# A change to a kernel

A Trainium2 kernel in raw Bass. Each change is traced through the code before it is run; then its result is given, and at the end why.

## The inputs

From the reference program:

~~~python
kernel_name = 'mk_cond_seq_d2_seqx_r2_331cf4'
~~~

The reference program's inputs, by name, type and shape:

~~~text
x: float32 [4, 1024, 512]
cond_1024: float32 [4, 512]
L0_cond_ln_g: float32 [512]
L0_cond_ln_b: float32 [512]
L0_cond_Wg: float32 [512, 512]
L0_cond_bg: float32 [512]
L0_cond_Wb: float32 [512, 512]
L0_cond_bb: float32 [512]
L0_cond_Wqkv: float32 [1536, 512]
L0_cond_bqkv: float32 [1536]
L0_cond_Wp: float32 [512, 512]
L0_cond_bp: float32 [512]
L0_cond_W1: float32 [2048, 512]
L0_cond_b1: float32 [2048]
L0_cond_W2: float32 [512, 2048]
L0_cond_b2: float32 [512]
L1_cond_g1: float32 [512]
L1_cond_w_ada1: float32 [1024, 512]
L1_cond_b_ada1: float32 [1024]
L1_cond_w_qkv: float32 [1536, 512]
L1_cond_b_qkv: float32 [1536]
L1_cond_w_proj: float32 [512, 512]
L1_cond_b_proj: float32 [512]
L1_cond_g2: float32 [512]
L1_cond_w_ada2: float32 [1024, 512]
L1_cond_b_ada2: float32 [1024]
L1_cond_w_fc1: float32 [2048, 512]
L1_cond_b_fc1: float32 [2048]
L1_cond_w_fc2: float32 [512, 2048]
L1_cond_b_fc2: float32 [512]
~~~

## The kernel

This version passes the check below. Parts that the changes do not touch are left out, as marked.

~~~python
from contextlib import ExitStack
from itertools import islice
import concourse.bass as bass
from concourse import mybir
FP32, BF16, F32R = mybir.dt.float32, mybir.dt.bfloat16, mybir.dt.float32r
ALU = mybir.AluOpType
ACT = mybir.ActivationFunctionType
AX = mybir.AxisListType
P = 128
B, T, D = 4, 1024, 512
H, HD = 16, 32
FF = 2048
TT = T // P
KC = D // P
FC = FF // P
HALF = 512
# ... lines 17 to 21 left out
MAGIC = 12582912.0
# ... lines 23 to 56 left out
def prepare(nc, ins, mods, wq, dws):
    ctx, sems = ExitStack(), Semaphores(nc)
    with ctx:
        sb = lambda n, s, d: ctx.enter_context(nc.sbuf_tensor(n, s, d))
# ... lines 61 to 79 left out
        ps = ctx.enter_context(nc.psum_tensor("p_ps", [P, 8, HALF], FP32))
# ... lines 81 to 85 left out
        s_rnd, s_tern, s_cT, s_cqT = sem("p_rnd"), sem("p_tern"), sem("p_cTps"), sem("p_cqT_ok")
        s_emb, s_v, s_cq, s_mout, s_mod = sem("p_emb"), sem("p_v"), sem("p_cq_ok"), sem("p_mout"), sem("p_mod_ok")
        of = [[g for g, piece in enumerate(PIECES) if piece[0] == i] for i in range(len(TERNARY))]
# ... lines 89 to 91 left out
        with nc.Block() as block:
# ... lines 93 to 119 left out
            def _(pe):
                pe.wait_ge(s_small, 16 * 10)
                pe.wait_ge(s_wgb, 32)
                for i in range(2):
                    for k in range(KC):
                        mm = pe.matmul(ps[0:B, i, :], cT[:, k, :], wgb[:, i, k, :], start=k == 0, stop=k == KC - 1)
# ... lines 126 to 128 left out
                for k in range(KC):
                    mm = pe.transpose(ps[:, 2, k * B:(k + 1) * B], cq[:, k * P:(k + 1) * P], ident4[:, :])
                mm.then_inc(s_cT, 1)
                pe.wait_ge(s_one, 1)
                for i in range(len(TERNARY)):
# ... lines 134 to 137 left out
                    for g in of[i]:
                        pe.wait_ge(s_sumA if g % 2 else s_sumD, g // 2 + 1)
                        mm = pe.matmul(total(i), ones[:, :], part[:, g:g + 1], start=g == of[i][0], stop=g == of[i][-1])
                    mm.then_inc(s_tot, 1)
                    if 1 <= i <= 2:
                        pe.wait_ge(s_cqT, 1)
                        for j in range(2):
                            for g in of[i - 1]:
                                pe.wait_ge(s_tern, g + 1)
                                _, a, k, n = PIECES[g]
                                for m in range(k):
                                    mm = pe.matmul(ps[0:B, 2 + 2 * i + j, :], cqT[:, a + m, :],
# ... lines 150 to 229 left out
class Attention:
# ... lines 231 to 240 left out
        sb = lambda n, s, d: ctx.enter_context(nc.sbuf_tensor(name + n, s, d))
        sem = lambda n: sems.new(name + n)
        self.nc, self.scale, self.out_scale, self.ident = nc, scale, out_scale, ident
# ... lines 244 to 268 left out
        self.s_mt = sem("mt")
# ... lines 270 to 367 left out
    def run_pool(self, pool, b):
        self.value(pool, 0, H * b, 0)
        def head(i, k, N, ok, steps):
# ... lines 371 to 377 left out
    def max_chunk(self, pe, N, j, c, round_):
# ... lines 379 to 382 left out
        pe.matmul(self.mx[c % 2], self.q[j][0:96, t * P:(t + 1) * P],
                  self.k[j][0:96, half * HALF:(half + 1) * HALF], start=True, stop=True).then_inc(self.s_mx, 1)
# ... lines 385 to 387 left out
    def scores(self, pe, N, j, s, round_):
# ... lines 389 to 392 left out
        for r in range(2):
            kt = 2 * i + r
            mm = pe.matmul(self.st[:, 2 * (s % 2) + r, :], self.k[j][:, kt * P:(kt + 1) * P],
                           self.q[j][:, u * HALF:(u + 1) * HALF], start=True, stop=True)
        mm.then_inc(self.s_st, 1)
# ... lines 398 to 411 left out
    def out_transpose(self, pe, U, u):
        pe.wait_ge(self.s_ots, U + 1 + 1)
        for t in range(4):
            for c in range(P // HD):
                mm = pe.matmul(self.ot[u][HD * c:HD * (c + 1), t * (HD + 1):(t + 1) * (HD + 1)],
                               self.ots[:, u, t * P + HD * c:t * P + HD * (c + 1)], self.fold[:, :], start=True, stop=True)
        mm.then_inc(self.s_otr, 1)
# ... lines 419 to 421 left out
    def run_pe(self, pe, b):
        def head(i, k, N, ok, steps):
            for s in range(steps):
# ... lines 425 to 451 left out
    def exp(self, act, k, N, s):
        S = STEPS * N + s
        act.wait_ge(self.s_st, S + 1 + self.ST_CREDIT)
        act.wait_ge(self.s_pv, self.ROUNDS * (2 * N + s // 4 - 2) + (2 * (s % 4) + 1) // 3 + 1 + self.PV_CREDIT)
        act.activation(self.p[:, s % self.NP, :], self.st[:, 2 * (s % 2):2 * (s % 2) + 2, :].rearrange("p a n -> p (a n)"),
                       ACT.Exp, scale=self.scale).then_inc(self.s_exp, 1)
    def m_row(self, act, N, j, u):
        act.wait_ge(self.s_mt, N + 2)
        act.activation(self.mrow[j][:, :], self.mt_ps[u], ACT.Copy).then_inc(self.s_mrow, 1)
    def out_copy(self, act, U, u):
        act.wait_ge(self.s_pv, self.ROUNDS * (U + 1) + self.PV_CREDIT)
        act.wait_ge(self.s_otr, U + 1)
        act.activation(self.ots[:, u, :], self.ot[u], ACT.Copy).then_inc(self.s_ots, 1)
    def run_act(self, act, b):
        def head(i, k, N, ok, steps):
            for s in range(steps):
# ... lines 468 to 474 left out
    def reduce_chunk(self, dve, N, c):
        dve.wait_ge(self.s_mx, CHUNKS * N + c + 1)
        dve.reduce_max(self.mxs[:, c:c + 1], self.mx[c % 2], axis=AX.X).then_inc(self.s_mxr, 1)
    def m_parts(self, dve, N):
        dve.wait_ge(self.s_mxr, CHUNKS * (N + 1) + 2)
        m = self.mxs[:, :].rearrange("p (t h) -> p t h", h=2)
        dve.tensor_reduce(self.mp[:, :, 0], m, AX.X, ALU.max, negate=True).then_inc(self.s_neg, 1)
        dve.tensor_reduce(self.mp[:, :, 1].bitcast(F32R), m, AX.X, ALU.max).then_inc(self.s_neg, 1)
        dve.wait_ge(self.s_mt, N + 1)
        dve.tensor_reduce(self.mh[:, 0:TT], m, AX.X, ALU.max, negate=True).then_inc(self.s_mhi, 1)
        dve.wait_ge(self.s_neg, 2 * (N + 1))
        dve.wait_ge(self.s_mhi, N + 1)
        with self.nc.allow_low_precision(reason="what fp32r leaves of an fp32 value fits fp32r"):
            dve.tensor_reduce(self.mh[:, TT:2 * TT], self.mp[:, :, :], AX.X, ALU.add).then_inc(self.s_mlo, 1)
    def divide(self, dve, U, u, n):
# ... lines 490 to 493 left out
        dve.scalar_tensor_tensor(self.tok[:, 4 * u:4 * u + 4, bass.ds(n * HD, HD)], o[:, :, 0:HD], self.out_scale,
                                 self.rec[:, u, :].rearrange("p (t a) -> p t a", a=1).broadcast_to([P, 4, HD]),
                                 ALU.mult, ALU.mult).then_inc(self.s_o, 1)
# ... lines 497 to 501 left out
    def run_dve(self, dve, b, spare):
        def head(i, k, N, ok, steps):
            for s in range(steps):
# ... lines 505 to 515 left out
def layer0(nc, ins, mod, x_in, x_out, ss1, ident, ps):
    ctx, sems = ExitStack(), Semaphores(nc)
    with ctx:
        sb = lambda n, s, d: ctx.enter_context(nc.sbuf_tensor("a_" + n, s, d))
# ... lines 520 to 525 left out
        hT = sb("hT", [P, KC * T], FP32)
        hT_f = hT[:, :].rearrange("p (k t) -> p k t", k=KC)
        tok = hT[:, :].rearrange("p (t d) -> p t d", t=TT)
# ... lines 529 to 539 left out
        rs = [sb(f"rs{i}", [P, TT], FP32) for i in range(2)]
# ... lines 541 to 566 left out
        with nc.Block() as block:
            @block.sync
            def _(sp):
                def front(b):
                    sp.dma_start(xn, x_in[bass.ds(b * T, T), :].rearrange("(t p) d -> p t d", p=P)).then_inc(s_x, 16)
                    for i in range(2):
                        with nc.allow_non_contiguous_dma(reason="512 values a batch"):
                            sp.dma_start(mod_p[:, i, :], mod[bass.ds(b, 1), i, :].rearrange("a (k p) -> p (a k)", p=P)).then_inc(s_mod, 16)
# ... lines 575 to 579 left out
                def batch(b, last):
                    def late():
                        if not last:
                            front(b + 1)
                        sp.dma_start(h1, x_in[bass.ds(b * T, T), :].rearrange("(t p) d -> p t d", p=P)).then_inc(s_res, 16)
                        sp.dma_start(wp, ins["wpT"].rearrange("(k p) n -> p k n", p=P)).then_inc(s_late, 16)
                        sp.dma_start(mod_r.rearrange("p i d -> p (i d)"),
                                     mod[bass.ds(b, 1), :, :].rearrange("a i d -> a (i d)").broadcast_to([P, 2 * D])).then_inc(s_late, 16)
# ... lines 588 to 590 left out
                    for t in range(TT):
                        sp.wait_ge(s_x1, TT * b + t + 1 + 1)
                        sp.dma_start(x_out[bass.ds(b * T + t * P, P), :], h1[:, t, :]).then_inc(s_store, 16)
# ... lines 594 to 597 left out
            def _(pool):
                att.setup_pool(pool)
                def batch(b, last):
# ... lines 601 to 603 left out
                    for t in range(TT):
                        pool.wait_ge(s_zt, TT * b + t + 1)
                        pool.tensor_tensor(h1[:, t, :], h1[:, t, :], mod_r[:, 1, :], ALU.add).then_inc(s_hb, 1)
                batches(pool, lambda b: None, batch)
            @block.tensor
            def _(pe):
                def front(b, prior):
                    for n, (c, k) in enumerate(HALVES):
# ... lines 612 to 615 left out
                        for i in range(4):
                            mm = pe.transpose(ps[:, n, i * P:(i + 1) * P], xn[:, 4 * c + i, k * P:(k + 1) * P], ident)
                        mm.then_inc(s_tr, 1)
# ... lines 619 to 623 left out
                def batch(b, last):
                    for v in range(2 * UN + TT):
# ... lines 626 to 633 left out
                        for k in range(KC):
                            if v < 2 * UN:
                                m, c = UNITS[v]
                                lhs, rhs = w[:, k, m * P:(m + 1) * P], hT_f[:, k, c * HALF:(c + 1) * HALF]
# ... lines 638 to 640 left out
                            mm = pe.matmul(ps[:, bank(v), :], lhs, rhs, start=k == 0, stop=k == KC - 1)
                        mm.then_inc(s_qk if v < 2 * UN else s_vp, 1)
# ... lines 643 to 649 left out
                    for n, (c, k) in enumerate(HALVES):
                        for i in range(4):
                            mm = pe.transpose(ps[:, n, i * P:(i + 1) * P], tok[:, 4 * c + i, k * P:(k + 1) * P], ident)
                        mm.then_inc(s_op, 1)
# ... lines 654 to 656 left out
                    for t in range(TT):
                        for k in range(KC):
                            mm = pe.matmul(ps[:, t, :], oT[:, k, t * P:(t + 1) * P], wp[:, k, :],
                                           start=k == 0, stop=k == KC - 1)
                        mm.then_inc(s_y, 1)
# ... lines 662 to 665 left out
            def _(act):
                def roots(b):
                    act.wait_ge(s_var, b + 1)
                    act.activation(sd[0][:, :], mv[0][:, :, 1], ACT.Sqrt, bias=LN_EPS).then_inc(s_sd, 1)
                def modulate(b):
                    act.wait_ge(s_mod, 32 * (b + 1))
                    for n, (c, k) in enumerate(HALVES):
                        if k % 2 == 0:
                            act.wait_ge(s_tr, UN * b + n + 1)
                            act.activation(hT_f[:, k, c * HALF:(c + 1) * HALF], ps[:, n, :], ACT.Identity,
                                           bias=mod_p[:, 1, k:k + 1], scale=mod_p[:, 0, k:k + 1]).then_inc(s_trA, 1)
# ... lines 677 to 681 left out
                def batch(b, last):
                    for v, (m, c) in enumerate(UNITS):
# ... lines 684 to 688 left out
                        act.activation(hi[:, m % KC, c * HALF:(c + 1) * HALF], ps[:, bank(v), :], ACT.Identity,
                                       bias=bqk[:, m:m + 1]).then_inc(s_hi, 1)
                    att.m_row(act, H * b, 0, 1)
                    att.run_act(act, b)
                    for n, (c, k) in enumerate(HALVES):
                        if k % 2 == 0:
                            act.wait_ge(s_op, UN * b + n + 1)
                            act.activation(oT[:, k, c * HALF:(c + 1) * HALF], ps[:, n, :], ACT.Copy).then_inc(s_opA, 1)
                    if not last:
                        roots(b + 1)
                    for t in range(TT):
                        act.wait_ge(s_var1, TT * b + t + 1)
                        act.activation(sd[1][:, t:t + 1], mv[1][:, t, 1:2], ACT.Sqrt, bias=LN_EPS).then_inc(s_sd1, 1)
                    if not last:
                        modulate(b + 1)
                    for t in range(TT):
                        act.wait_ge(s_x1, TT * b + t + 1 + 1)
                        act.activation(xv[:, t, :], h1[:, t, :], ACT.Square, accum_out=ss1[:, bass.ds(TT * b + t, 1)]).then_inc(s_ss, 1)
# ... lines 707 to 710 left out
            def _(dve):
# ... lines 712 to 721 left out
                def normalize(ch, b):
                    dve.wait_ge(s_sd, b + 1)
                    dve.wait_ge(s_var, b + 1)
                    ch.mark(dve.reciprocal(rs[0][:, :], sd[0][:, :]))
                    ch.wait()
                    for t in range(TT):
                        dve.tensor_scalar(xn[:, t, :], xn[:, t, :], mv[0][:, t, 0:1], rs[0][:, t:t + 1],
                                          ALU.subtract, ALU.mult).then_inc(s_z, 1)
                    ch.close()
                def modulate(b):
                    dve.wait_ge(s_mod, 32 * (b + 1))
                    for n, (c, k) in enumerate(HALVES):
                        if k % 2 == 1:
                            dve.wait_ge(s_tr, UN * b + n + 1)
                            dve.tensor_scalar(hT_f[:, k, c * HALF:(c + 1) * HALF], ps[:, n, :],
                                              mod_p[:, 0, k:k + 1], mod_p[:, 1, k:k + 1], ALU.mult, ALU.add).then_inc(s_trD, 1)
# ... lines 738 to 748 left out
                def batch(b, last):
                    for v in range(2 * UN + TT):
                        if v < 2 * UN:
# ... lines 752 to 754 left out
                            cols = slice(c * HALF, (c + 1) * HALF)
                            dve.scalar_tensor_tensor(lo[:, m % KC, cols], ps[:, bank(v), :], bqk[:, m:m + 1],
                                                     hi[:, m % KC, cols], ALU.add, ALU.subtract).then_inc(s_lo, 1)
                        else:
# ... lines 759 to 761 left out
                            dve.tensor_tensor(xv[:, t, :], ps[:, bank(v), :], bv[:, :], ALU.add).then_inc(s_val, 1)
# ... lines 763 to 765 left out
                    def spare(i):
# ... lines 767 to 771 left out
                        if i < TT:
                            dve.tensor_tensor(h1[:, i, :], h1[:, i, :], bp, ALU.add).then_inc(s_xb, 1)
# ... lines 774 to 778 left out
                    for n, (c, k) in enumerate(HALVES):
                        if k % 2 == 1:
                            dve.wait_ge(s_op, UN * b + n + 1)
                            dve.tensor_copy(oT[:, k, c * HALF:(c + 1) * HALF], ps[:, n, :]).then_inc(s_opD, 1)
# ... lines 783 to 785 left out
                    for t in range(TT + 2):
                        if t == TT and not last:
                            modulate(b + 1)
                        if t < TT:
                            dve.wait_ge(s_y, TT * b + t + 1)
                            dve.wait_ge(s_xb, TT * b + t + 1)
                            dve.tensor_tensor(h1[:, t, :], ps[:, t, :], h1[:, t, :], ALU.add).then_inc(s_h1, 1)
                        if 1 <= t <= TT:
                            dve.wait_ge(s_sd1, TT * b + t)
                            cht.mark(dve.reciprocal(rs[1][:, t - 1:t], sd[1][:, t - 1:t]))
                        if t >= 2:
                            cht.mark(dve.tensor_tensor(xv[:, t - 2, :], xv[:, t - 2, :], mod_r[:, 0, :], ALU.mult))
# ... lines 798 to 803 left out
                        if 1 <= t <= TT:
                            dve.wait_ge(s_var1, TT * b + t)
                            dve.tensor_scalar(xv[:, t - 1, :], h1[:, t - 1, :], mv[1][:, t - 1, 0:1], rs[1][:, t - 1:t],
                                              ALU.subtract, ALU.mult).then_inc(s_zt, 1)
                        if t >= 2:
                            dve.wait_ge(s_hb, TT * b + t - 1)
                            dve.tensor_tensor(h1[:, t - 2, :], h1[:, t - 2, :], xv[:, t - 2, :], ALU.add).then_inc(s_x1, 1)
# ... lines 811 to 815 left out
def layer1a(nc, ins, mod, wq, dws, x_in, x_out, ss1, ss2, ident, identb, ps):
    ctx, sems = ExitStack(), Semaphores(nc)
    with ctx:
        sb = lambda n, s, d: ctx.enter_context(nc.sbuf_tensor("b_" + n, s, d))
# ... lines 820 to 830 left out
        rs = sb("rs", [P, B * TT], FP32)
# ... lines 832 to 838 left out
        xq = late[2][:, 0:2 * T].bitcast(BF16).rearrange("p (t d) -> p t d", t=TT)
        xq = [xq[:, t, :] for t in range(TT)]
# ... lines 841 to 848 left out
        s_rnd = [sem(f"rnd{i}") for i in range(2)]
        s_q = [sem(f"q{i}") for i in range(2)]
# ... lines 851 to 853 left out
        KINDS = {"X": (KC, sem("xt"), sem("xtc")),
# ... lines 855 to 862 left out
        xqT = att.p[:, 2:4, :].rearrange("p a n -> p (a n)").bitcast(BF16).rearrange("p (k t) -> p k t", k=KC)
# ... lines 864 to 866 left out
        def parts(v):
            m, c = UNITS[v]
            return [x[:, m % KC, c * HALF:(c + 1) * HALF] for x in (stage[0:2] if m < KC else stage[2:4])]
        def products(nxt, tail):
            kinds = {"X": KC, "R": 2, "QK": UN, "V": TT} if nxt else {}
            kinds |= {"T": KC, "Y": TT} if tail else {}
            left = {kind: iter(range(n)) for kind, n in kinds.items()}
            order = [(kind, n) for kind, take in (("X", KC), ("R", 2), ("QK", 10), ("T", KC), ("QK", 2), ("Y", TT),
# ... lines 875 to 890 left out
        with nc.Block() as block:
            @block.sync
            def _(sp):
                def front(b):
                    sp.dma_start(xn, x_in[bass.ds(b * T, T), :].rearrange("(t p) d -> p t d", p=P)).then_inc(s_x, 16)
                    sp.dma_start(mod_r[:, :, :].rearrange("p i d -> p (i d)"),
                                 mod[bass.ds(b, 1), :, :].rearrange("a i d -> a (i d)").broadcast_to([P, 2 * D])).then_inc(s_mod, 16)
                def attend(b, last):
# ... lines 899 to 904 left out
                    sp.dma_start(xv[:, :, :], x_in[bass.ds(b * T, T), :].rearrange("(t p) d -> p t d", p=P)).then_inc(s_res, 16)
                def work(order, nxt, tail):
                    if nxt is not None:
                        att.first_loads(sp, nxt)
                    if tail is not None:
                        for t in range(TT):
                            sp.wait_ge(s_x2, TT * tail + t + 1)
                            sp.dma_start(x_out[bass.ds(tail * T + t * P, P), :], xv[:, t, :]).then_inc(s_store, 16)
# ... lines 913 to 920 left out
            def _(pool):
# ... lines 922 to 924 left out
                def work(order, nxt, tail):
                    if tail is not None:
                        pool.wait_ge(s_late, 16 * (tail + 1))
                        pool.wait_ge(s_res, 16 * (tail + 1))
                        for t in range(TT):
                            pool.tensor_tensor(xv[:, t, :], xv[:, t, :], bp, ALU.add).then_inc(s_xb, 1)
                    if nxt is not None:
                        for v in range(OWN, UN):
                            pool.wait_ge(s_whole, (UN - OWN) * nxt + v - OWN + 1)
                            hi, lo = parts(v)
                            pool.tensor_tensor(lo, qf[:, v % 4, :], hi.bitcast(FP32), ALU.subtract).then_inc(s_lo, 1)
# ... lines 936 to 941 left out
            def _(pe):
# ... lines 943 to 951 left out
                def work(order, nxt, tail):
                    for kind, n, bank, before, part in order:
# ... lines 954 to 956 left out
                        if kind in "XT":
                            i, src = (0, xq) if kind == "X" else (1, tokq)
                            for t in range(TT):
                                if n == 0:
                                    pe.wait_ge(s_q[i], TT * (tail if i else nxt) + t + 1)
                                mm = pe.transpose(out.bitcast(BF16)[:, t * P:(t + 1) * P], src[t][:, n * P:(n + 1) * P], identb)
                        elif kind == "R":
                            pe.wait_ge(s_dg, nxt + 1)
                            mm = pe.matmul(out, ones[:, :], diag[:, 4 * n:4 * n + 4, :], start=True, stop=True)
                        else:
                            if n == 0:
                                pe.wait_ge(KINDS["T" if kind == "Y" else "X"][2], KC * ((tail if kind == "Y" else nxt) + 1))
                            for k in range(KC):
                                if kind == "QK":
                                    m, c = UNITS[n]
                                    lhs, rhs = w[:, k, m * P:(m + 1) * P], xqT[:, k, c * HALF:(c + 1) * HALF]
                                elif kind == "V":
                                    lhs, rhs = xqT[:, k, n * P:(n + 1) * P], w[:, k, 2 * D:3 * D]
                                else:
                                    lhs, rhs = tokqT[:, k, n, :], wp[:, k, :]
                                mm = pe.matmul(out, lhs, rhs, start=k == 0, stop=k == KC - 1)
                        mm.then_inc(KINDS[kind][1], 1)
# ... lines 979 to 984 left out
            def _(act):
                act.wait_ge(s_ms, 1)
                act.activation(rs[:, :], ms[:, :], ACT.Sqrt).then_inc(s_sd, 1)
# ... lines 988 to 990 left out
                def round_(i, b, src):
                    act.wait_ge(s_sc[i], b + 1)
                    for t in range(TT):
                        act.activation(src[:, t, :], src[:, t, :], ACT.Identity, bias=MAGIC,
                                       scale=am[:, i, 3, t:t + 1]).then_inc(s_rnd[i], 1)
                def work(order, nxt, tail):
# ... lines 997 to 1001 left out
                    for kind, n, bank, before, part in order:
                        if kind == "Y":
                            act.wait_ge(s_x2, TT * tail + n + 1)
                            act.activation(tok[:, n, :], xv[:, n, :], ACT.Square, accum_out=ss2[:, bass.ds(TT * tail + n, 1)]).then_inc(s_ss, 1)
                            if (kind, n) == m_at:
                                att.m_row(act, H * nxt, 0, 1)
                        if kind not in ("X", "QK", "T"):
                            continue
                        if kind == "QK":
# ... lines 1011 to 1014 left out
                            act.activation(parts(n)[0], qf[:, n % 4, :], ACT.Identity, bias=bqk[:, m:m + 1]).then_inc(s_hi, 1)
                            if n >= OWN:
                                act.wait_ge(s_hi, UN * nxt + n + 1)
                                act.activation(qf[:, n % 4, :], qf[:, n % 4, :], ACT.Identity,
                                               bias=bqk[:, m:m + 1]).then_inc(s_whole, 1)
                            if n == 3 and tail is not None:
                                round_(1, tail, tok)
                        else:
                            act.wait_ge(KINDS[kind][1], count(kind, n, nxt, tail))
                            if kind == "X":
                                dst, src = xqT[:, n, :], ps[:, bank, :].bitcast(BF16)
                            else:
                                dst, src = tokqT[:, n, :, :], ps[:, bank, :].bitcast(BF16).rearrange("p (t c) -> p t c", t=TT)
                            act.activation(dst, src, ACT.Copy).then_inc(KINDS[kind][2], 1)
# ... lines 1029 to 1037 left out
            def _(dve):
                SC = TT + 3
                FRONT = 2 * TT + SC
                def absmax(ch, i, src, t):
                    ch.mark(dve.tensor_reduce(am[:, i, 0, t:t + 1], src[:, t, :], AX.X, ALU.max, apply_absolute_value=True))
                def scales(ch, i, i_w):
# ... lines 1044 to 1047 left out
                    ch.mark(dve.tensor_scalar(am[:, i, 4, :], am[:, i, 1, :], dws[:, i_w:i_w + 1], 1.0 / 127.0, ALU.mult, ALU.mult))
                    ch.wait()
                    dve.tensor_scalar(am[:, i, 3, :], am[:, i, 2, :], 127.0, None, ALU.mult).then_inc(s_sc[i], 1)
                def eight_bits(i, b, t, src, dst):
                    dve.wait_ge(s_rnd[i], TT * b + t + 1)
                    if i == 1 and t > 0:
                        dve.wait_ge(s_q[1], TT * b + t)
                    dve.tensor_scalar(dst[t], src[:, t, :], MAGIC, -128.0, ALU.subtract, ALU.max).then_inc(s_q[i], 1)
                def norm(ch, b, t, stage_):
                    if stage_ == 0:
                        ch.mark(dve.scalar_tensor_tensor(xn[:, t, :], xn[:, t, :], rs[:, bass.ds(TT * b + t, 1)], mod_r[:, 0, :],
                                                         ALU.mult, ALU.mult))
                    elif stage_ == 1:
                        ch.mark(dve.tensor_tensor(xn[:, t, :], xn[:, t, :], mod_r[:, 1, :], ALU.add))
                    else:
                        absmax(ch, 0, xn, t)
                def end_front(ch):
                    scales(ch, 0, W_AT["qkv"])
                    dve.tensor_tensor(diag, ident.rearrange("p (a c) -> p a c", a=1).broadcast_to([P, TT, P]),
                                      am[:, 0, 4, :].rearrange("p (t a) -> p t a", a=1).broadcast_to([P, TT, P]), ALU.mult).then_inc(s_dg, 1)
# ... lines 1068 to 1088 left out
                def work(order, nxt, tail):
# ... lines 1090 to 1092 left out
                    for t in range(TT):
                        if tail is not None:
                            absmax(ch, 1, tok, t)
                        if nxt is not None:
                            eight_bits(0, nxt, t, xn, xq)
# ... lines 1098 to 1103 left out
                    for kind, n, bank, before, part in order:
                        if kind not in "XT":
                            src = ps[:, bank, :]
                            dve.wait_ge(KINDS[kind][1], count(kind, n, nxt, tail))
                            if kind == "R":
                                ins_ = dve.tensor_copy(dqr[:, n * HALF:(n + 1) * HALF], src)
                            elif kind == "QK":
# ... lines 1111 to 1115 left out
                                ins_ = dve.tensor_tensor(qf[:, n % 4, :], src, dqr[:, c * HALF:(c + 1) * HALF], ALU.mult)
                                after = {1: [0], 2: [1], 3: [2, 3]}.get(n, [])
                            elif kind == "V":
# ... lines 1119 to 1122 left out
                                ins_ = dve.scalar_tensor_tensor(xv[:, n, :], src, am[:, 0, 4, n:n + 1], bv[:, :],
                                                                ALU.mult, ALU.add)
                            else:
                                dve.wait_ge(s_xb, TT * tail + n + 1 + 1)
                                ins_ = dve.scalar_tensor_tensor(xv[:, n, :], src, am[:, 1, 4, n:n + 1], xv[:, n, :],
                                                                ALU.mult, ALU.add)
                            ins_.then_inc(KINDS[kind][2], 1)
                            for v in after if kind == "QK" else []:
                                dve.wait_ge(s_hi, UN * nxt + v + 1)
                                hi, lo = parts(v)
                                dve.scalar_tensor_tensor(lo, qf[:, v, :], bqk[:, UNITS[v][0]:UNITS[v][0] + 1], hi,
                                                         ALU.add, ALU.subtract).then_inc(s_lo, 1)
# ... lines 1135 to 1139 left out
                dve.tensor_scalar(ms[:, :], ss1, 1.0 / D, RMS_EPS, ALU.mult, ALU.add).then_inc(s_ms, 1)
                dve.wait_ge(s_sd, 1)
                dve.reciprocal(rs[:, :], rs[:, :]).then_inc(s_rs, 1)
                dve.wait_ge(s_rs, 1)
                att.credits_dve(dve)
                ch = Chain(dve, s_vf, 0, FRONT)
                loads(0)
                for stage_ in range(3):
                    for t in range(TT):
                        norm(ch, 0, t, stage_)
                    ch.wait()
                end_front(ch)
                dve.wait_ge(s_w, 16 * 4)
                rounds(dve, attend, work)
        sems.clear()
# ... lines 1155 to 1161 stand in the diff
        sem = lambda n: sems.new("c_" + n)
        w1 = sb("w1", [P, KC, FF], BF16)
        w2 = sb("w2", [P, FC, D], BF16)
        b1 = sb("b1", [P, FF], FP32)
        b2 = sb("b2", [P, D], FP32)
        mod_r = sb("mod_r", [P, B, 2, D], FP32)
        x = sb("x", [P, N, D], FP32)
# ... lines 1169 to 1175 stand in the diff
        rs = sb("rs", [P, N], FP32)
        am = sb("am", [P, 2, 4, N], FP32)
        f1 = ps[:, 0:4, :]
        xt_ps = ps[:, 4, :].bitcast(BF16)
        ht_ps = [ps[:, 5, :].bitcast(BF16), ps[:, 6, :].bitcast(BF16)]
        f2 = ps[:, 7, :]
        col = lambda i, j, n: am[:, i, j, bass.ds(n, 1)]
        s_w1, s_w2, s_b, s_mod = sem("w1_in"), sem("w2_in"), sem("b_in"), sem("mod_in")
        s_x = [sem(f"xin{b}") for b in range(B)]
        s_ms, s_sd, s_rs = sem("ms_ok"), sem("sd"), sem("rs_ok")
        s_v = [sem(f"v_chain{i}") for i in range(2)]
        s_xn, s_xm, s_xs, s_xb = sem("xn"), sem("xm"), sem("xs"), sem("xb_ok")
        s_sc, s_rnd, s_q = ([sem(f"{a}{i}") for i in range(2)] for a in ("sc", "rnd", "q"))
        s_xt, s_xtc, s_f1, s_h, s_g = sem("xt"), sem("xtc"), sem("f1"), sem("h_ok"), sem("g")
        s_ht, s_hc, s_f2, s_o, s_st = sem("ht"), sem("hc"), sem("f2"), sem("o"), sem("store")
        CH = 3
        def steps(eng, stages, before_loop=lambda: None):
# ... lines 1193 to 1207 stand in the diff
                for b in range(B):
                    sp.dma_start(x[:, TT * b:TT * (b + 1), :],
                                 x_in[b * T:(b + 1) * T, :].rearrange("(t p) d -> p t d", p=P)).then_inc(s_x[b], 16)
                    if b == 0:
                        sp.dma_start(mod_r[:, :, :, :].rearrange("p b i d -> p (b i d)"),
                                     rows(mod.rearrange("b i d -> (b i d)"), P)).then_inc(s_mod, 16)
                        sp.dma_start(w1[:, :, :], wq["fc1"]).then_inc(s_w1, 16)
                        for dst, n in ((b2, "b_fc2"), (b1, "b_fc1")):
                            sp.dma_start(dst[:, :], rows(ins[n], P)).then_inc(s_b, 16)
                        sp.dma_start(w2[:, :, :], wq["fc2"]).then_inc(s_w2, 16)
                def store(n, r):
                    sp.wait_ge(s_o, n + 1 + 1)
                    sp.dma_start(out[bass.ds(n * P, P), :], x[:, bass.ds(n, 1), :].rearrange("p a d -> p (a d)")).then_inc(s_st, 16)
                with sp.Fori(0, N) as n:
                    store(n, 0)
                sp.wait_ge(s_st, 16 * N)
            xt = lambda n: x[:, bass.ds(n, 1), :].rearrange("p a d -> p (a d)")
            mt = lambda n, i: mod_r[:, bass.ds(n // TT, 1), i, :].rearrange("p a d -> p (a d)")
            @block.gpsimd
            def _(pool):
                pool.wait_ge(s_mod, 16)
# ... lines 1229 to 1238 stand in the diff
            @block.tensor
            def _(pe):
                pe.wait_ge(s_w1, 16)
                def x_transpose(n, r):
# ... lines 1243 to 1249 stand in the diff
                    for j in range(4):
# ... lines 1251 to 1257 stand in the diff
                    pe.wait_ge(s_q[1], n + 1)
# ... lines 1259 to 1265 stand in the diff
                    pe.wait_ge(s_o, n + 1)
# ... lines 1267 to 1275 stand in the diff
                act.activation(rs[:, :], ms[:, :], ACT.Sqrt).then_inc(s_sd, 1)
                act.sem_inc(s_xtc, 1)
                act.sem_inc(s_hc, 2)
                act.wait_ge(s_rs, 1)
                act.wait_ge(s_x[0], 16)
                def all_x():
                    for b in range(1, B):
                        act.wait_ge(s_x[b], 16)
# ... lines 1284 to 1296 stand in the diff
                        part = h[:, r, c * 2 * HALF:(c + 1) * 2 * HALF]
                        act.activation(part, part, ACT.Gelu).then_inc(s_g, 1)
                def h_round(n, r):
                    act.wait_ge(s_sc[1], n + 1)
                    act.activation(h[:, r, :], h[:, r, :], ACT.Identity, bias=MAGIC, scale=col(1, 2, n)).then_inc(s_rnd[1], 1)
# ... lines 1302 to 1308 stand in the diff
                dve.tensor_scalar(ms[:, :], ss2, 1.0 / D, RMS_EPS, ALU.mult, ALU.add).then_inc(s_ms, 1)
                dve.wait_ge(s_sd, 1)
                dve.reciprocal(rs[:, :], rs[:, :]).then_inc(s_rs, 1)
                dve.wait_ge(s_rs, 1)
                dve.wait_ge(s_mod, 16)
                dve.wait_ge(s_x[0], 16)
                dve.wait_ge(s_b, 32)
                dve.sem_inc(s_h, 2)
                dve.sem_inc(s_o, 1)
                def done(i, n, k):
                    dve.wait_ge(s_v[i], CH * n + k)
                def maximum(i):
                    def stage(n, r):
                        if i == 0:
# ... lines 1323 to 1329 stand in the diff
                    def stage(n, r):
                        done(i, n, 1)
                        dve.tensor_scalar(col(i, 1, n), col(i, 0, n), Q_EPS, 1.0 / 127.0, ALU.max, ALU.mult).then_inc(s_v[i], 1)
                    return stage
                def inverse(i):
                    def stage(n, r):
                        done(i, n, 2)
                        dve.reciprocal(col(i, 2, n), col(i, 1, n)).then_inc(s_sc[i], 1)
                    return stage
                def factor(i):
                    w_at = W_AT["fc2" if i else "fc1"]
                    def stage(n, r):
                        dve.tensor_scalar(col(i, 3, n), col(i, 1, n), dws[:, w_at:w_at + 1], None, ALU.mult).then_inc(s_v[i], 1)
# ... lines 1343 to 1353 stand in the diff
                        dve.scalar_tensor_tensor(h[:, r, cols], f1[:, 2 * c:2 * c + 2, :].rearrange("p a n -> p (a n)"),
# ... lines 1355 to 1368 stand in the diff
    with ctx:
        dram = lambda n, s, d: nc.dram_tensor(n, s, d).ap()
        mods = [dram(f"mod{i}", [B, 2, D], FP32) for i in range(3)]
        wq = {n: dram(f"wq_{n}", [P, k, c], BF16) for n, k, c in TERNARY}
        x1, x2 = dram("x1", [B * T, D], FP32), dram("x2", [B * T, D], FP32)
        ident = ctx.enter_context(nc.sbuf_tensor("ident", [P, P], FP32))
        identb = ctx.enter_context(nc.sbuf_tensor("identb", [P, P], BF16))
        dws = ctx.enter_context(nc.sbuf_tensor("dws", [P, len(TERNARY)], FP32))
        ss1 = ctx.enter_context(nc.sbuf_tensor("ss1", [P, B * TT], FP32))
        ss2 = ctx.enter_context(nc.sbuf_tensor("ss2", [P, B * TT], FP32))
        s_id = ctx.enter_context(nc.semaphore("ident_ok"))
        with nc.Block() as block:
# ... lines 1381 to 1384 left out
            def _(dve):
                dve.wait_ge(s_id, 2)
                dve.tensor_copy(identb[:, :], ident[:, :]).then_inc(s_id, 1)
                dve.wait_ge(s_id, 3)
        prepare(nc, ins, mods, wq, dws)
        ps = ctx.enter_context(nc.psum_tensor("ps", [P, 8, HALF], FP32))
        layer0(nc, ins, mods[0], x_in, x1, ss1[:, :], ident[:, :], ps)
        layer1a(nc, ins, mods[1], wq, dws, x1, x2, ss1[:, :], ss2[:, :], ident[:, :], identb[:, :], ps)
        layer1b(nc, ins, mods[2], wq, dws, x2, x_out, ss2[:, :], identb[:, :], ps)
# ... lines 1394 to 1419 left out
~~~

## The check

Each version is built for the chip and then run in the instruction-level simulator with its race detector on. The run must end, and the outputs must be finite and agree with the reference within bounds. A version can fail by a data race, a semaphore race, a deadlock, NaN or inf, wrong values, a read of memory that it has not written, or a refusal by the build. The simulator fills memory that was never written with NaN and refuses most reads of bytes that still belong to an earlier tile.

## Change 1, to the kernel above

~~~diff
--- before.py
+++ after.py
@@ -1155,7 +1155,8 @@
 def layer1b(nc, ins, mod, wq, dws, x_in, out, ss2, identb, ps):
     N = B * TT
     FIRST, AHEAD = -5, 5
-    LOOPS = (N - 1 - AHEAD) // 2
+    UNROLL = 4
+    LOOPS = (N - 1 - AHEAD) // UNROLL
     ctx, sems = ExitStack(), Semaphores(nc)
     with ctx:
         sb = lambda n, s, d: ctx.enter_context(nc.sbuf_tensor("c_" + n, s, d))
@@ -1169,7 +1170,7 @@
         tk = sb("tk", [P, 2, D], FP32)
         xq = sb("xq", [P, 2, D], BF16)
         xqT = sb("xqT", [P, 2, KC, P], BF16)
-        h = sb("h", [P, 2, FF], FP32)
+        h = sb("h", [P, UNROLL, FF], FP32)
         hq = sb("hq", [P, 2, FF], BF16)
         hT = sb("hT", [P, 2, FC, P], BF16)
         ms = sb("ms", [P, N], FP32)
@@ -1193,15 +1194,15 @@
             def step(n, r, every):
                 for o, f in stages:
                     if every or 0 <= n + o < N:
-                        f(n + o, (r + o) % 2)
+                        f(n + o, (r + o) % UNROLL)
             for n in range(FIRST, 1):
-                step(n, n % 2, False)
+                step(n, n % UNROLL, False)
             before_loop()
             with eng.Fori(0, LOOPS) as i:
-                for r in range(2):
-                    step(2 * i + 1 + r, 1 - r, True)
-            for n in range(1 + 2 * LOOPS, N + 1):
-                step(n, n % 2, False)
+                for r in range(UNROLL):
+                    step(UNROLL * i + 1 + r, (1 + r) % UNROLL, True)
+            for n in range(1 + UNROLL * LOOPS, N + 1):
+                step(n, n % UNROLL, False)
         with nc.Block() as block:
             @block.sync
             def _(sp):
@@ -1229,10 +1230,10 @@
                 pool.wait_ge(s_b, 32)
                 def modulate(n, r):
                     pool.wait_ge(s_xn, n + 1)
-                    pool.tensor_tensor(tk[:, r, :], tk[:, r, :], mt(n, 0), ALU.mult).then_inc(s_xm, 1)
+                    pool.tensor_tensor(tk[:, r % 2, :], tk[:, r % 2, :], mt(n, 0), ALU.mult).then_inc(s_xm, 1)
                 def shift(n, r):
                     pool.wait_ge(s_xm, n + 1)
-                    pool.tensor_tensor(tk[:, r, :], tk[:, r, :], mt(n, 1), ALU.add).then_inc(s_xs, 1)
+                    pool.tensor_tensor(tk[:, r % 2, :], tk[:, r % 2, :], mt(n, 1), ALU.add).then_inc(s_xs, 1)
                 def bias(n, r):
                     pool.tensor_tensor(xt(n), xt(n), b2[:, :], ALU.add).then_inc(s_xb, 1)
                 steps(pool, ((5, modulate), (5, shift), (5, bias)))
@@ -1243,7 +1244,7 @@
                     pe.wait_ge(s_q[0], n + 1)
                     pe.wait_ge(s_xtc, n + 1)
                     for k in range(KC):
-                        mm = pe.transpose(xt_ps[:, k * P:(k + 1) * P], xq[:, r, k * P:(k + 1) * P], identb)
+                        mm = pe.transpose(xt_ps[:, k * P:(k + 1) * P], xq[:, r % 2, k * P:(k + 1) * P], identb)
                     mm.then_inc(s_xt, 1)
                 def fc1(n, r):
                     pe.wait_ge(s_xtc, n + 1 + 1)
@@ -1251,7 +1252,7 @@
                         if j % 2 == 0:
                             pe.wait_ge(s_h, 2 * n + j // 2 + 1)
                         for k in range(KC):
-                            mm = pe.matmul(f1[:, j, :], xqT[:, r, k, :], w1[:, k, j * HALF:(j + 1) * HALF],
+                            mm = pe.matmul(f1[:, j, :], xqT[:, r % 2, k, :], w1[:, k, j * HALF:(j + 1) * HALF],
                                            start=k == 0, stop=k == KC - 1)
                         mm.then_inc(s_f1, 1)
                 def h_transpose(n, r):
@@ -1259,7 +1260,7 @@
                     for k in range(FC):
                         if k % 8 == 0:
                             pe.wait_ge(s_hc, 2 * n + k // 8 + 1)
-                        mm = pe.transpose(ht_ps[k // 8][:, k % 8 * P:(k % 8 + 1) * P], hq[:, r, k * P:(k + 1) * P], identb)
+                        mm = pe.transpose(ht_ps[k // 8][:, k % 8 * P:(k % 8 + 1) * P], hq[:, r % 2, k * P:(k + 1) * P], identb)
                         if k % 8 == 7:
                             mm.then_inc(s_ht, 1)
                 def fc2(n, r):
@@ -1267,9 +1268,9 @@
                     for k in range(FC):
                         if k % 8 == 0:
                             pe.wait_ge(s_hc, 2 * n + k // 8 + 1 + 2)
-                        mm = pe.matmul(f2, hT[:, r, k, :], w2[:, k, :], start=k == 0, stop=k == FC - 1)
+                        mm = pe.matmul(f2, hT[:, r % 2, k, :], w2[:, k, :], start=k == 0, stop=k == FC - 1)
                     mm.then_inc(s_f2, 1)
-                steps(pe, ((-1, fc2), (3, x_transpose), (3, fc1), (0, h_transpose)), lambda: pe.wait_ge(s_w2, 16))
+                steps(pe, ((3, x_transpose), (3, fc1), (0, h_transpose), (0, fc2)), lambda: pe.wait_ge(s_w2, 16))
             @block.scalar
             def _(act):
                 act.wait_ge(s_ms, 1)
@@ -1284,13 +1285,13 @@
                 def x_scale(n, r):
                     if not isinstance(n, int) or n >= 2:
                         act.wait_ge(s_q[0], n - 1)
-                    act.activation(tk[:, r, :], xt(n), ACT.Copy, scale=rs[:, bass.ds(n, 1)]).then_inc(s_xn, 1)
+                    act.activation(tk[:, r % 2, :], xt(n), ACT.Copy, scale=rs[:, bass.ds(n, 1)]).then_inc(s_xn, 1)
                 def x_round(n, r):
                     act.wait_ge(s_sc[0], n + 1)
-                    act.activation(tk[:, r, :], tk[:, r, :], ACT.Identity, bias=MAGIC, scale=col(0, 2, n)).then_inc(s_rnd[0], 1)
+                    act.activation(tk[:, r % 2, :], tk[:, r % 2, :], ACT.Identity, bias=MAGIC, scale=col(0, 2, n)).then_inc(s_rnd[0], 1)
                 def x_copy(n, r):
                     act.wait_ge(s_xt, n + 1)
-                    act.activation(xqT[:, r, :, :].rearrange("p k t -> p (k t)"), xt_ps[:, 0:D], ACT.Copy).then_inc(s_xtc, 1)
+                    act.activation(xqT[:, r % 2, :, :].rearrange("p k t -> p (k t)"), xt_ps[:, 0:D], ACT.Copy).then_inc(s_xtc, 1)
                 def gelu(n, r):
                     for c in range(2):
                         act.wait_ge(s_h, 2 * n + c + 1 + 2)
@@ -1302,7 +1303,7 @@
                 def h_copy(n, r):
                     for c in range(2):
                         act.wait_ge(s_ht, 2 * n + c + 1)
-                        act.activation(hT[:, r, 8 * c:8 * c + 8, :].rearrange("p k t -> p (k t)"), ht_ps[c], ACT.Copy).then_inc(s_hc, 1)
+                        act.activation(hT[:, r % 2, 8 * c:8 * c + 8, :].rearrange("p k t -> p (k t)"), ht_ps[c], ACT.Copy).then_inc(s_hc, 1)
                 steps(act, ((1, gelu), (0, h_round), (3, x_copy), (5, x_scale), (4, x_round), (0, h_copy)), all_x)
             @block.vector
             def _(dve):
@@ -1323,7 +1324,7 @@
                             dve.wait_ge(s_xs, n + 1)
                         else:
                             dve.wait_ge(s_g, 2 * n + 2)
-                        dve.tensor_reduce(col(i, 0, n), (tk if i == 0 else h)[:, r, :], AX.X, ALU.max,
+                        dve.tensor_reduce(col(i, 0, n), (tk[:, r % 2, :] if i == 0 else h[:, r, :]), AX.X, ALU.max,
                                           apply_absolute_value=True).then_inc(s_v[i], 1)
                     return stage
                 def clipped(i):
@@ -1343,11 +1344,11 @@
                     return stage
                 def x_bits(n, r):
                     dve.wait_ge(s_rnd[0], n + 1)
-                    dve.tensor_scalar(xq[:, r, :], tk[:, r, :], MAGIC, -128.0, ALU.subtract, ALU.max).then_inc(s_q[0], 1)
+                    dve.tensor_scalar(xq[:, r % 2, :], tk[:, r % 2, :], MAGIC, -128.0, ALU.subtract, ALU.max).then_inc(s_q[0], 1)
                 def hidden(n, r):
                     done(0, n, 3)
-                    if not isinstance(n, int) or n >= 2:
-                        dve.wait_ge(s_q[1], n - 1)
+                    if not isinstance(n, int) or n >= UNROLL:
+                        dve.wait_ge(s_q[1], n - UNROLL + 1)
                     for c in range(2):
                         dve.wait_ge(s_f1, 4 * n + 2 * c + 2)
                         cols = slice(c * 2 * HALF, (c + 1) * 2 * HALF)
@@ -1355,14 +1356,14 @@
                                                  col(0, 3, n), b1[:, cols], ALU.mult, ALU.add).then_inc(s_h, 1)
                 def h_bits(n, r):
                     dve.wait_ge(s_rnd[1], n + 1)
-                    dve.tensor_scalar(hq[:, r, :], h[:, r, :], MAGIC, -128.0, ALU.subtract, ALU.max).then_inc(s_q[1], 1)
+                    dve.tensor_scalar(hq[:, r % 2, :], h[:, r, :], MAGIC, -128.0, ALU.subtract, ALU.max).then_inc(s_q[1], 1)
                 def residual(n, r):
                     done(1, n, 3)
                     dve.wait_ge(s_f2, n + 1)
                     dve.wait_ge(s_xb, n + 1)
                     dve.scalar_tensor_tensor(xt(n), f2, col(1, 3, n), xt(n), ALU.mult, ALU.add).then_inc(s_o, 1)
                 steps(dve, ((0, maximum(1)), (0, clipped(1)), (4, maximum(0)), (0, inverse(1)), (4, clipped(0)), (0, factor(1)),
-                            (4, inverse(0)), (4, factor(0)), (3, x_bits), (0, h_bits), (2, hidden), (-1, residual)))
+                            (4, inverse(0)), (4, factor(0)), (3, x_bits), (2, hidden), (0, h_bits), (-1, residual)))
         sems.clear()
 def build(nc, ins, x_in, x_out):
     ctx = ExitStack()
~~~

### Trace

1. The diff, hunk by hunk.
- `UNROLL = 4`, `LOOPS = (N - 1 - AHEAD) // UNROLL`: loop trip count.
- `h` goes from 2 to 4 slots of FF fp32.
- `steps`: slot argument modulo 4, loop body of 4 steps, new tail start.
- Pool `modulate`, `shift`: `tk` slot becomes `r % 2`.
- PE: `xq`, `xqT`, `hq`, `hT` slots become `r % 2`. The stage list moves `fc2` from offset -1, first, to offset 0, last. The hook `lambda: pe.wait_ge(s_w2, 16)` is kept.
- ACT: `tk`, `xqT`, `hT` slots become `r % 2`.
- DVE: `maximum` slices `tk` by `r % 2` and `h` by `r`. `x_bits` and `h_bits` reduce their slots, `hidden` waits on `s_q[1] >= n - UNROLL + 1`, and `hidden` moves before `h_bits`.

2. Loop coverage. N = 32, so LOOPS = 26 // 4 = 6. Steps -5..0 are static, 1..24 are in the loop, and 25..32 are static. The last loop step reaches n + 5 = 29 < 32 and the first reaches n - 1 = 0, so `every=True` stays in range. At i = 0, r = 3 the step is 4 with slot 0, and 4 % 4 = 0. At i = 5, r = 3 it is step 24 with slot 0. At step -5 Python gives slot 3, and `x_scale(0)` gets (3 + 5) % 4 = 0. Each stage therefore receives item mod 4, and its `r % 2` is item mod 2. The indexing is consistent.

3. Space. `h` grows by 16 KiB. The tensors are w1 16, w2 16, b1 8, b2 2, mod_r 16, x 64, tk 4, xq 2, xqT 2, h 32, hq 8 and hT 8 KiB, which makes 178 KiB plus about 2 KiB of small ones. The Trainium skill's SBUF page gives about 208 KiB usable, so this fits.

4. Is a slot of `h` overwritten too early? `hidden(m)` writes slot m % 4, last used by item m - 4. It waits for `s_q[1] >= m - 3`, which is reached when `h_bits(m-4)` completes. For m = 4 the wait is 1; for m = 31 it is 28. `h_bits(m-4)` itself waits on `s_rnd[1]`, so the in-place rounding is over too. Items 0..3 need no wait. The four-slot ring holds.

5. Does swapping `hidden` and `h_bits` create a cycle? At DVE step n, `hidden(n+2)` needs `fc1(n+2)`, which is PE step n-1, and `h_bits(n-2)`, DVE step n-2. `h_bits(n)` needs `h_round(n)`, which sits in ACT step n behind `gelu(n+1)`. That gelu needs `hidden(n+1)`, DVE step n-1. Then `h_round(n)` needs `inverse(1)` of n, earlier in DVE step n. Nothing closes a cycle.

6. Does the moved `fc2` create a cycle? PE step n runs `x_transpose(n+3)`, `fc1(n+3)`, `h_transpose(n)`, `fc2(n)`. `fc1(n+3)` needs `x_copy(n+3)` in ACT step n and `hidden(n+2)` in DVE step n, before `h_bits`. `h_transpose(n)` needs `h_bits(n)` and `h_copy(n-1)`. `fc2(n)` waits `s_hc >= 2n + 3` and `2n + 4`, which with the credit of 2 means both halves of `h_copy(n)`, the end of ACT step n. It also waits `s_o >= n + 1`: credit 1 plus `residual(n-1)`, the last stage of DVE step n, which needs `fc2(n-1)` from PE step n-1. ACT step n's other waits are `x_bits(n+3)` and `inverse(0)` of n+4, both before `hidden(n+2)` in DVE step n. Progress is assured.

7. Two-slot buffers under the new order. `hT`: `h_copy(n)` waits on `h_transpose(n)`, which PE issues after `fc2(n-1)`; matmuls complete in program order, so `fc2(n-2)` has finished reading. `hq`: `h_bits(n)` follows `h_round(n)`, which ACT issues after `h_copy(n-1)`, whose `s_ht` wait covers `h_transpose(n-1)`. `xq`: `x_bits(n)` waits for `x_round(n)`, issued after `x_copy(n-1)` waited for its transpose. `tk` is guarded by `s_q[0] >= n - 1`. Bank 7 for `f2` is guarded by `s_o`. These close.

8. Who makes `w2` ready for PE? SP issues `sp.dma_start(w2[:, :, :], wq["fc2"]).then_inc(s_w2, 16)`. The only printed wait is the `before_loop` hook on PE. In `steps`, `for n in range(FIRST, 1): step(n, ...)` runs -5..0, and only then comes `before_loop()`. Before the change `fc2` had offset -1: at step 0 it addressed item -1 and was skipped, so `fc2(0)` ran at step 1, behind the hook. Now at step 0 the offset is 0, and `0 <= 0 < N` holds, so `fc2(0)` is issued in the prologue and reads `w2[:, k, :]` for k = 0..15 ahead of `pe.wait_ge(s_w2, 16)`.

9. Could another wait order it? The prologue waits of PE are `s_w1`, `s_q`, `s_xtc`, `s_h`, `s_hc` and `s_o`. DVE waits for `s_x[0]`, `s_mod` and `s_b`, and Pool for `s_mod` and `s_b`; none of these counts the w2 transfer. ACT's `all_x` hook waits for `s_x[1..3]`, queued after w2, but it too comes after step 0, and `h_copy(0)` is in step 0. Queue position alone gives PE no order either: the Trainium skill's DMA page says completion is not FIFO per issuing engine. The store waits on SP follow later work. So the DMA write of `w2` and sixteen PE reads are unordered.

10. Effect in time. The 2 MiB load may well have landed before `fc2(0)` starts, since step 0 lies behind five fill steps, so the values may be right. The missing order remains on every schedule, and the race detector looks for exactly that. If the load were late on a chip, stale bytes would be read.

11. Weighing. Loop bounds, slots, space, ring waits and progress all close. One fault stands: `fc2(0)` in step 0 reads `w2` before the only wait on `s_w2`. The forecast is a data race between the w2 DMA and the PE matmul.

Verdict before the run: it fails with a data race (chance of passing: 4 in 100).

### Result

The version failed with a data race.

~~~text
RaceCondition: Single-core race (core 0)
READ(c_w2) without proper synchronization with prior op WRITE(c_w2) that updates c_w2_in to 16, but this READ only waited on c_w2_in >= 0 since its last clear or decrement (224 increments before that are not counted). The prior op is SDMA packets on HWDGE queue of SP (qSPDynamicHW) engines 0,1,2,3,4,5,6,7,8,9,10,11,12,13,14,15 (#1048 on engine 0).
Prior Instruction I-18579 :  SP DMACopy out=[dt.bfloat16@c_w2_set:[[8192, 128], [1, 8192]]] in=[dt.bfloat16@wq_fc2_set:[[8192, 128], [1, 8192]]] queue=qSPDynamicHW mode=Copy oob_is_err=True cce_op=AluOpType.bypass single_packet=False ant_dge_precooked=True  update:S[c_w2_in]+=16
Current Instruction I-18894 :  PE Matmult wait:S[c_hc]>=3 out=[dt.float32@ps_set+3584:[[4096, 128], [1, 512]]] in=[dt.bfloat16@c_w2_set:[[8192, 128], [1, 512]], dt.bfloat16@c_hT_set:[[4096, 128], [1, 128]]] start_tensor_calc=True stop_tensor_calc=False tile_size=(128, 128) tile_position=(0, 0) 
~~~

## Trying a fix

Step 8 of the trace found this fault. I-18579 is SP's load of `w2`, raising `c_w2_in` by 16; I-18894 is the first matmul of `fc2(0)`, waiting only for `c_hc` >= 3, which is 2 * 0 + 0 + 1 + 2. The repair must put the `s_w2` wait ahead of that matmul.

~~~diff
--- before.py
+++ after.py
@@ -1265,4 +1265,6 @@
                             mm.then_inc(s_ht, 1)
                 def fc2(n, r):
+                    if isinstance(n, int) and n == 0:
+                        pe.wait_ge(s_w2, 16)
                     pe.wait_ge(s_o, n + 1)
                     for k in range(FC):
@@ -1271,5 +1273,5 @@
                         mm = pe.matmul(f2, hT[:, r % 2, k, :], w2[:, k, :], start=k == 0, stop=k == FC - 1)
                     mm.then_inc(s_f2, 1)
-                steps(pe, ((3, x_transpose), (3, fc1), (0, h_transpose), (0, fc2)), lambda: pe.wait_ge(s_w2, 16))
+                steps(pe, ((3, x_transpose), (3, fc1), (0, h_transpose), (0, fc2)))
             @block.scalar
             def _(act):
~~~

`fc2(0)` runs once, in static step 0, so its wait precedes every read of `w2`, those in the loop included. SP issues the load ahead of its store waits, so the new wait should not close a cycle. Space, slots and the other counts stay as they were. The remaining risk is a second fault in the four-slot ring or the new stage order, hidden until now; recounting the `h`, `hq`, `hT` and `f2` guards shows none. Chance of passing: 91 in 100.

The patched version passed the check.

The run confirms that the wait inside `fc2` for item 0 orders every PE read of `w2` behind the load, and the check met no second fault, though the patched version was not run on a chip. The patch cures the fault. The moved stage and the four slots of `h` stay; all it gives up is that `fc2(0)` may start before `w2` has landed. No other printed stage reads `w2`.

## Why change 1 failed

The message shows the rule that decides the case: a read of `w2` must be ordered, by its own engine's wait or through a chain of waits on other engines, after the DMA's increment of the semaphore to 16. The DMA page of the Trainium skill agrees that only the full increment proves the data landed. Before the change, offset -1 made step 0 skip `fc2`, so its item 0 ran at step 1, behind the hook.

On a chip. It has no such order either, so a late load would give stale weights. Whether it would be late in practice is not run.

The trace in hindsight. Step 8 decided it, and step 9 ruled out the other waits, including ACT's `all_x`. Recounted: 26 // 4 = 6 loop trips over steps 1 to 24, 178 KiB of large tensors, ring waits of 1 at item 4 and 28 at item 31, and `s_hc` targets 3 and 4 for item 0. Step 10's remark that the values may still be right stays open, since the run stopped at the race. The close of the moved `fc2` and of `hT` in steps 6 and 7 is supported by the patched version, which keeps that stage list. It also keeps the wait of step 4, `n - UNROLL + 1`, and the swap of `hidden` and `h_bits` of step 5, so its pass supports both.

To carry over. When a stage's offset in a software pipeline changes, recompute, for each load that the stage reads, the step at which its first item that reads that load runs, and check that the one-time wait for the load, such as one in a hook after the prologue, still comes before it.
